# A change to a kernel

A Trainium2 kernel in raw Bass. Each change is traced through the code before it is run; then its result is given, and at the end why.

## The inputs

From the reference program:

~~~python
kernel_name = 'mk_adj_preln_d1_adj_r2_bc9330'
_drawn_inputs = setup_inputs
def setup_inputs(seed: int=0):
    np.random.seed(seed)
    _w = jnp.asarray
    def _rec_inputs():
        import jax
        import jax.numpy as jnp
        _gk = jax.random.key(seed)
        x = -0.0002928 + 1 * jax.random.normal(jax.random.fold_in(_gk, 1), (64, 128, 256), jnp.float32)
        _a = jax.random.bernoulli(jax.random.fold_in(_gk, 2), 0.125, (64, 128, 128))
        adj = _a.astype(jnp.int32)
        return (x, adj)
    x, adj = _rec_inputs()
    def _L0_gnn_setup():
        import jax, jax.numpy as jnp
        import numpy as np
        L = 3
        D = 256
        B, N = (8, 512)
        EPS = 1e-05
        def layernorm(x, gamma, beta):
            mu = jnp.mean(x, axis=-1, keepdims=True)
            var = jnp.var(x, axis=-1, keepdims=True)
            return (x - mu) * jax.lax.rsqrt(var + EPS) * gamma + beta
        key = jax.random.key(seed)
        ks = jax.random.split(key, 12)
        s = 1.0 / np.sqrt(D)
        node_features = jax.random.normal(ks[0], (B, N, D), dtype=jnp.float32)
        adjacency_matrix = jax.random.randint(ks[1], (B, N, N), 0, 2, dtype=jnp.int32)
        return {'node_features': node_features, 'adjacency_matrix': adjacency_matrix, 'attn_w': jax.random.normal(ks[2], (L, 2 * D), dtype=jnp.float32) * (1.0 / np.sqrt(2 * D)), 'attn_b': jax.random.normal(ks[3], (L,), dtype=jnp.float32) * 0.01, 'W1': jax.random.normal(ks[4], (L, D, 4 * D), dtype=jnp.float32) * s, 'b1': jnp.zeros((L, 4 * D), dtype=jnp.float32), 'W2': jax.random.normal(ks[5], (L, 4 * D, D), dtype=jnp.float32) * (1.0 / np.sqrt(4 * D)), 'b2': jnp.zeros((L, D), dtype=jnp.float32), 'g1': jnp.ones((L, D), dtype=jnp.float32), 'beta1': jnp.zeros((L, D), dtype=jnp.float32), 'g2': jnp.ones((L, D), dtype=jnp.float32), 'beta2': jnp.zeros((L, D), dtype=jnp.float32)}
    _L0_gnn_all = _L0_gnn_setup()
    _L0_gnn_in = {k: v for k, v in _L0_gnn_all.items() if k in ('attn_w', 'attn_b', 'W1', 'b1', 'W2', 'b2', 'g1', 'beta1', 'g2', 'beta2')}
    del _L0_gnn_all
    return {'x': x, 'adj': adj, 'L0_gnn_attn_w': _L0_gnn_in['attn_w'], 'L0_gnn_attn_b': _L0_gnn_in['attn_b'], 'L0_gnn_W1': _L0_gnn_in['W1'], 'L0_gnn_b1': _L0_gnn_in['b1'], 'L0_gnn_W2': _L0_gnn_in['W2'], 'L0_gnn_b2': _L0_gnn_in['b2'], 'L0_gnn_g1': _L0_gnn_in['g1'], 'L0_gnn_beta1': _L0_gnn_in['beta1'], 'L0_gnn_g2': _L0_gnn_in['g2'], 'L0_gnn_beta2': _L0_gnn_in['beta2']}
def setup_inputs(seed=0):
    import zlib
    import numpy as np
    out = dict(_drawn_inputs(seed))
    spreads = {'L0_gnn_b1': (0.0, 0.1),
     'L0_gnn_b2': (0.0, 0.1),
     'L0_gnn_g1': (1.0, 0.2),
     'L0_gnn_beta1': (0.0, 0.1),
     'L0_gnn_g2': (1.0, 0.2),
     'L0_gnn_beta2': (0.0, 0.1)}
    factors = {'L0_gnn_attn_b': 64.0}
    for name, (base, spread) in spreads.items():
        noise = np.random.default_rng([zlib.crc32(name.encode()), seed]).standard_normal(out[name].shape)
        drawn = base * np.exp(spread * noise) if base else spread * noise
        out[name] = jnp.asarray(drawn.astype(out[name].dtype))
    for name, factor in factors.items():
        out[name] = (out[name] * factor).astype(out[name].dtype)
    return out
~~~

## The kernel

This version passes the check below. Parts that the changes do not touch are left out, as marked.

~~~python
from contextlib import ExitStack
import concourse.bass as bass
from concourse import mybir
from concourse.alu_op_type import AluOpType as ALU
ACT = mybir.ActivationFunctionType
AX_X = mybir.AxisListType.X
F32 = mybir.dt.float32
F32R = mybir.dt.float32r
BF16 = mybir.dt.bfloat16
I32 = mybir.dt.int32
P = 128
GPI = 4
TOK = GPI * P
EPS = 1e-5
SLOPE = 0.2
BIG = 3.0e38
LAG = 2
def gnn_kernel(nc, x, adj, attn_w, attn_b, W1, b1, W2, b2, g1, beta1, g2, beta2, out):
    B, N, D = x.shape
    L, _, HID = W1.shape
    assert N == P and D % P == 0 and HID % P == 0 and B % GPI == 0
    ITEMS = B // GPI
    KD = D // P
    KH = HID // P
    BANKS = GPI * D // 512
    PER = GPI // BANKS
    STEPS = L * ITEMS
    assert KH % 4 == 0 and ITEMS % 2 == 0 and BANKS == 2 and KD == 2 and GPI * P == 512
    with ExitStack() as ctx:
        def sb(name, shape, dt=F32):
            return ctx.enter_context(nc.sbuf_tensor(name, shape, dt))
        def ps(name, shape):
            return ctx.enter_context(nc.psum_tensor(name, shape, F32))
        def sem(name):
            return ctx.enter_context(nc.semaphore(name))
        xs = sb("xs", [P, ITEMS, GPI, D])
        masked = sb("masked", [P, ITEMS, GPI, P], BF16)
        sij = sb("sij", [P, ITEMS, 2 * GPI])
        W1hi = sb("W1hi", [P, KD, HID], F32R)
        W1lo = sb("W1lo", [P, KD, HID], F32R)
        W2hi = sb("W2hi", [P, KH, D], F32R)
        W2lo = sb("W2lo", [P, KH, D], F32R)
        W1raw = sb("W1raw", [P, KD, HID])
        W2raw = sb("W2raw", [P, KH, D])
        aw = sb("aw", [P, L, 2, D])
# ... lines 46 to 59 stand in the diff
        eT = sb("eT", [P, GPI, P])
        tmax = sb("tmax", [P, GPI])
        negm = sb("negm", [P, GPI])
        den = sb("den", [P, GPI])
# ... lines 64 to 98 stand in the diff
        in_bn = sem("in_bn")
        in_mv = sem("in_mv")
        in_rs = sem("in_rs")
        in_nmr = sem("in_nmr")
# ... lines 103 to 109 stand in the diff
        t_ready = sem("t_ready")
        max_steps = sem("max_steps")
        exp_done = sem("exp_done")
        et_ready = sem("et_ready")
        et_copied = sem("et_copied")
        rden_ready = sem("rden_ready")
        agg_ready = sem("agg_ready")
        r_done = sem("r_done")
        bn1 = sem("bn1")
        mv1_done = sem("mv1_done")
# ... lines 120 to 127 stand in the diff
        w2_done = sem("w2_done")
        bn2 = sem("bn2")
        mv2_done = sem("mv2_done")
        f_free = sem("f_free")
        rs2_steps = sem("rs2_steps")
        x_done = sem("x_done")
        o_ready = sem("o_ready")
# ... lines 135 to 146 stand in the diff
                    body(l, 2 * j + head, 1)
                    body(l, 2 * j + head + 1, 0)
                for i in range(tail, ITEMS):
                    body(l, i, i % 2)
        def at(l, i, off):
            n = l * ITEMS + i + off
            if isinstance(n, int) and not 0 <= n < STEPS:
                return None
            return n
        def group(l, i, off):
            if isinstance(i, int):
                return (i + off) % ITEMS
# ... lines 159 to 212 stand in the diff
            nc.gpsimd.memset(ident[:, :], 0.0).then_inc(s_id, 1)
            nc.gpsimd.memset(mhalf[:, :], -0.5).then_inc(s_id, 1)
            nc.gpsimd.memset(epsc[:, :], EPS).then_inc(s_id, 1)
            pool.wait_ge(s_id, 3)
            nc.gpsimd.affine_select(out=ident[:, :], in_=ident[:, :], compare_op=ALU.not_equal, fill=1.0,
                                    base=0, pattern=[[-1, P]], channel_multiplier=1).then_inc(s_id, 1)
            def rstd(n, mv, mv_done, ve, rs, steps_sem):
                pool.wait_ge(mv_done, GPI * (n + 1))
                nc.gpsimd.tensor_tensor(ve[:, :], mv[:, :, 1], epsc[:, :], ALU.add).then_inc(steps_sem, 1)
                pool.wait_ge(steps_sem, 2 * n + 1)
                nc.gpsimd.tensor_tensor(rs[:, :], ve[:, :], mhalf[:, :], ALU.pow).then_inc(steps_sem, 1)
            def split_w1(l, c):
                cols = slice(c * P, (c + 1) * P)
                if l:
                    pool.wait_ge(u_ready, KH * (ITEMS * l - 1) + c + 1)
                nc.gpsimd.tensor_copy(W1hi[:, :, cols], W1raw[:, :, cols]).then_inc(w_hi, 1)
                pool.wait_ge(w_hi, 2 * (KH * l + c) + 1)
                nc.gpsimd.tensor_tensor(W1lo[:, :, cols], W1raw[:, :, cols], W1hi[:, :, cols].bitcast(F32),
                                        ALU.subtract).then_inc(w1_ready, 1)
            def split_w2(l, c):
                if l:
                    pool.wait_ge(w2_done, KH * (ITEMS * l - 1) + c + 1)
                nc.gpsimd.tensor_copy(W2hi[:, c, :], W2raw[:, c, :]).then_inc(w_hi, 1)
                pool.wait_ge(w_hi, 2 * (KH * l + c) + 2)
                nc.gpsimd.tensor_tensor(W2lo[:, c, :], W2raw[:, c, :], W2hi[:, c, :].bitcast(F32),
                                        ALU.subtract).then_inc(w2_ready, 1)
            def split_layer(l):
                pool.wait_ge(s_w1raw, 16 * (l + 1))
                pool.wait_ge(s_w2raw, 16 * (l + 1))
# ... lines 242 to 284 stand in the diff
                after(act, rden_ready, n)
                for q in range(GPI):
                    nc.scalar.activation(e[:, q, :], t[:, q, :], ACT.Exp, bias=negm[:, q:q + 1],
                                         accum_out=den[:, q:q + 1]).then_inc(exp_done, 1)
            def copy_eT(n):
# ... lines 290 to 301 stand in the diff
                after(act, glo_ready, m - 1)
                nc.scalar.activation(G[:, c % 2, :], U[:, c % 2, :], ACT.Gelu, bias=b1c[:, l, c:c + 1]).then_inc(gelu_done, 1)
# ... lines 304 to 320 stand in the diff
        @block.vector
# ... lines 322 to 385 stand in the diff
                for q in range(GPI):
                    nc.vector.scalar_tensor_tensor(
                        out=t[:, q, :], in0=T[:, 0, q * P:(q + 1) * P], scalar=ssc[:, p, q:q + 1],
                        in1=masked[:, g, q, :], op0=ALU.add, op1=ALU.add).then_inc(t_ready, 1)
                dve.wait_ge(t_ready, GPI * (n + 1))
                nc.vector.scalar_tensor_tensor(out=t[:, :, :], in0=t[:, :, :], scalar=SLOPE, in1=t[:, :, :],
                                               op0=ALU.mult, op1=ALU.max).then_inc(max_steps, 1)
                dve.wait_ge(max_steps, 3 * n + 1)
                nc.vector.tensor_reduce(tmax[:, :], t[:, :, :], AX_X, ALU.max).then_inc(max_steps, 1)
                dve.wait_ge(max_steps, 3 * n + 2)
                nc.vector.tensor_scalar(negm[:, :], tmax[:, :], -1.0, None, ALU.mult).then_inc(max_steps, 1)
            def reciprocal(n):
                dve.wait_ge(exp_done, GPI * (n + 1))
                nc.vector.reciprocal(rden[:, :], den[:, :]).then_inc(rden_ready, 1)
            def residual(n, g):
                dve.wait_ge(rden_ready, n + 1)
                after(dve, ht_psum, KD * n)
                for q in range(GPI):
                    dve.wait_ge(agg_ready, BANKS * n + q // PER + 1)
                    nc.vector.scalar_tensor_tensor(
                        out=r[:, q, :], in0=T[:, q // PER, (q % PER) * D:(q % PER + 1) * D],
                        scalar=rden[:, q:q + 1], in1=xs[:, g, q, :], op0=ALU.mult, op1=ALU.add).then_inc(r_done, 1)
            def statistics1(n):
                for q in range(GPI):
                    dve.wait_ge(r_done, GPI * n + q + 1)
                    nc.vector.bn_stats(st1[:, q, :], r[:, q, :]).then_inc(bn1, 1)
            def aggregate1(n):
                for q in range(GPI):
                    nc.vector.bn_aggr(mv1[:, q, :], st1[:, q, :]).then_inc(mv1_done, 1)
            def normalise1(n):
                dve.wait_ge(rs1_steps, 2 * n + 2)
                for q in range(GPI):
                    nc.vector.tensor_scalar(r[:, q, :], r[:, q, :], mv1[:, q, 0:1], rs1[:, q:q + 1],
                                            ALU.subtract, ALU.mult).then_inc(n1_done, 1)
# ... lines 420 to 431 stand in the diff
                after(dve, w2_done, m - 3)
                nc.vector.tensor_tensor(Glo[c % 4][:, :], G[:, c % 2, :], Ghi[c % 4][:, :].bitcast(F32),
                                        ALU.subtract).then_inc(glo_ready, 1)
            def f_of(p, q):
                return F[:, p, q // PER, (q % PER) * D:(q % PER + 1) * D]
            def statistics2(n, p):
                dve.wait_ge(w2_done, KH * (n + 1))
                for q in range(GPI):
                    nc.vector.bn_stats(st2[:, q, :], f_of(p, q)).then_inc(bn2, 1)
            def aggregate2(n):
                for q in range(GPI):
                    nc.vector.bn_aggr(mv2[:, q, :], st2[:, q, :]).then_inc(mv2_done, 1)
            def centre2(n, g, p, l):
                for q in range(GPI):
                    dve.wait_ge(mv2_done, GPI * n + q + 1)
                    nc.vector.scalar_tensor_tensor(out=xs[:, g, q, :], in0=f_of(p, q), scalar=mv2[:, q, 0:1],
                                                   in1=g2r[:, l, :], op0=ALU.subtract, op1=ALU.mult).then_inc(f_free, 1)
            def finish2(n, g, l):
                dve.wait_ge(rs2_steps, 2 * n + 2)
                for q in range(GPI):
# ... lines 452 to 509 stand in the diff
            dve.wait_ge(bn2, GPI * STEPS)
            aggregate2(last)
            centre2(last, ITEMS - 1, last % 2, L - 1)
            finish2(last, ITEMS - 1, L - 1)
        @block.tensor
# ... lines 515 to 528 stand in the diff
            def aggregate(n, g):
                pe.wait_ge(et_copied, n + 1)
                pe.wait_ge(t_ready, GPI * (n + 1))
                for q in range(GPI):
                    last = nc.tensor.matmul(T[:, q // PER, (q % PER) * D:(q % PER + 1) * D], eT[:, q, :],
                                            xs[:, g, q, :], start=True, stop=True, skip_group_check=True)
                    if q % PER == PER - 1:
                        last.then_inc(agg_ready, 1)
            def transpose_h(n):
                pe.wait_ge(n1_done, GPI * (n + 1))
                for k in range(KD):
                    for q in range(GPI):
                        last = nc.tensor.transpose(T[:, k, q * P:(q + 1) * P], r[:, q, k * P:(k + 1) * P], ident[:, :])
                    last.then_inc(ht_psum, 1)
            def w1(n, p, l, c, first):
                m = KH * n + c
# ... lines 545 to 551 stand in the diff
                for at_, (w, h, k) in enumerate(pairs):
                    last = nc.tensor.matmul(U[:, c % 2, :], w[:, k, cols], h[:, k, :],
                                            start=(at_ == 0), stop=(at_ == len(pairs) - 1))
# ... lines 555 to 571 stand in the diff
                    pe.wait_ge(w2_ready, KH * l + c + 1)
                pe.wait_ge(gelu_done, 2 * m + 2)
                pe.wait_ge(glo_ready, m + 1)
                for q in range(GPI):
                    toks = slice(q * P, (q + 1) * P)
                    dst = F[:, p, q // PER, (q % PER) * D:(q % PER + 1) * D]
                    for g, w in ((Ghi[c % 4], W2hi), (Ghi[c % 4], W2lo), (Glo[c % 4], W2hi)):
                        last = nc.tensor.matmul(dst, g[:, toks], w[:, c, :], start=False, stop=(c == KH - 1),
# ... lines 580 to 586 stand in the diff
            transpose_h(0)
            sj_rows(1, 1)
            def body(l, i, p):
                n, nxt, far, prev = at(l, i, 0), at(l, i, 1), at(l, i, 2), at(l, i, -1)
                first = isinstance(i, int) and i == 0
                for c in range(KH):
                    w1(n, p, l, c, first)
                    if c < LAG:
                        if prev is not None:
# ... lines 596 to 611 stand in the diff
                w2(STEPS - 1, (STEPS - 1) % 2, L - 1, c, False)
_INS = ['x', 'adj', 'L0_gnn_attn_w', 'L0_gnn_attn_b', 'L0_gnn_W1', 'L0_gnn_b1', 'L0_gnn_W2', 'L0_gnn_b2',
        'L0_gnn_g1', 'L0_gnn_beta1', 'L0_gnn_g2', 'L0_gnn_beta2']
_OUTS = [((64, 128, 256), 'float32')]
def kernel(**inputs):
    import numpy as _np
    import concourse.bacc as _bacc
    from concourse import mybir as _mybir
    from concourse.bass_utils import run_bass_kernel_spmd as _run
    nc = _bacc.Bacc("TRN2", target_bir_lowering=False, num_devices=1)
    arrays, args = {}, []
    for name in _INS:
        a = _np.ascontiguousarray(inputs[name])
        arrays[f"in_{name}_dram"] = a
        args.append(nc.dram_tensor(f"in_{name}_dram", a.shape, _mybir.dt.from_np(a.dtype), kind="ExternalInput").ap())
    for i, (shape, dtype) in enumerate(_OUTS):
        dt = _mybir.dt.from_np(_np.dtype(dtype))
        args.append(nc.dram_tensor(f"out_{i}_dram", shape, dt, kind="ExternalOutput").ap())
# ... lines 630 to 632 left out
~~~

## The check

Each version is built for the chip and then run in the instruction-level simulator with its race detector on. The run must end, and the outputs must be finite and agree with the reference within bounds. A version can fail by a data race, a semaphore race, a deadlock, NaN or inf, wrong values, a read of memory that it has not written, or a refusal by the build. The simulator fills memory that was never written with NaN and refuses most reads of bytes that still belong to an earlier tile.

## Change 1, to the kernel above

~~~diff
--- before.py
+++ after.py
@@ -46,14 +46,13 @@
         ab = sb("ab", [P, L])
         g2r = sb("g2r", [P, L, D])
         be2r = sb("be2r", [P, L, D])
-        b2s = sb("b2s", [P, L, D], F32R)
         b1c = sb("b1c", [P, L, KH])
         g1c = sb("g1c", [P, L, KD])
         be1c = sb("be1c", [P, L, KD])
+        b2c = sb("b2c", [P, L, KD])
         ident = sb("ident", [P, P])
-        identr = sb("identr", [P, P], F32R)
-        ones = sb("ones", [P, P], F32R)
-        xin = sb("xin", [P, 2, GPI, D])
+        xin = sb("xin", [P, GPI, D])
+        adjin = sb("adjin", [P, GPI, P], I32)
         ssc = sb("ssc", [P, 2, 2 * GPI])
         t = sb("t", [P, GPI, P])
         e = sb("e", [P, GPI, P])
@@ -64,35 +63,40 @@
         rden = sb("rden", [P, GPI])
         r = sb("r", [P, GPI, D])
         hT = sb("hT", [P, KD, TOK])
+        hTb = sb("hTb", [P, KD, TOK])
         Hhi = [sb(f"Hhi{b}", [P, KD, TOK], F32R) for b in range(2)]
         Hlo = [sb(f"Hlo{b}", [P, KD, TOK], F32R) for b in range(2)]
         G = sb("G", [P, 2, TOK])
         Ghi = [sb(f"Ghi{b}", [P, TOK], F32R) for b in range(4)]
         Glo = [sb(f"Glo{b}", [P, TOK], F32R) for b in range(4)]
         junk = sb("junk", [P, 2, D], BF16)
+        st0 = sb("st0", [P, GPI, 6])
         st1 = sb("st1", [P, GPI, 6])
         st2 = sb("st2", [P, GPI, 6])
+        mv0 = sb("mv0", [P, GPI, 2])
         mv1 = sb("mv1", [P, GPI, 2])
         mv2 = sb("mv2", [P, GPI, 2])
+        ve0 = sb("ve0", [P, GPI])
         ve1 = sb("ve1", [P, GPI])
         ve2 = sb("ve2", [P, GPI])
+        rs0 = sb("rs0", [P, GPI])
         rs1 = sb("rs1", [P, GPI])
         rs2 = sb("rs2", [P, GPI])
-        nmr = sb("nmr", [P, 2, GPI])
+        nmr = sb("nmr", [P, GPI])
         mhalf = sb("mhalf", [P, GPI])
         epsc = sb("epsc", [P, GPI])
         U = ps("U", [P, 2, 512])
         F = ps("F", [P, 2, BANKS, 512])
         T = ps("T", [P, 2, 512])
         s_const = sem("s_const")
+        s_const2 = sem("s_const2")
         s_w1raw = sem("s_w1raw")
         s_w2raw = sem("s_w2raw")
-        s_xin = [sem(f"s_xin{b}") for b in range(2)]
-        s_adj = [sem(f"s_adj{b}") for b in range(2)]
+        s_xin = sem("s_xin")
+        s_adj = sem("s_adj")
         s_out = sem("s_out")
         s_id = sem("s_id")
-        s_prep = sem("s_prep")
-        s_b2z = sem("s_b2z")
+        s_b2 = sem("s_b2")
         w1_ready = sem("w1_ready")
         w2_ready = sem("w2_ready")
         w_hi = sem("w_hi")
@@ -103,7 +107,9 @@
         x0_done = sem("x0_done")
         mask_done = sem("mask_done")
         mask_ready = sem("mask_ready")
+        dots0_done = sem("dots0_done")
         dots_done = sem("dots_done")
+        s0_ready = sem("s0_ready")
         s_ready = sem("s_ready")
         s_copied = sem("s_copied")
         sjb_ready = sem("sjb_ready")
@@ -120,8 +126,9 @@
         rs1_steps = sem("rs1_steps")
         n1_done = sem("n1_done")
         ht_psum = sem("ht_psum")
-        ht_full = sem("ht_full")
-        h_split = sem("h_split")
+        h_act = sem("h_act")
+        h_lo = sem("h_lo")
+        f_open = sem("f_open")
         u_ready = sem("u_ready")
         gelu_done = sem("gelu_done")
         glo_ready = sem("glo_ready")
@@ -135,12 +142,11 @@
         x_g = x.rearrange("(i q) n d -> i n q d", q=GPI)
         out_g = out.rearrange("(i q) n d -> i n q d", q=GPI)
         adj_g = adj.rearrange("(i q) n m -> i n q m", q=GPI)
-        adjin = [e[:, :, :].bitcast(I32), eT[:, :, :].bitcast(I32)]
-        CONSTS = 9
+        CONSTS = 6
         def steps(engine, body):
             for l in range(L):
                 head = 3 if l == 0 else 1
-                tail = ITEMS - 1 if l < L - 1 else ITEMS - 3
+                tail = ITEMS - 3 if l in (0, L - 1) else ITEMS - 1
                 for i in range(head):
                     body(l, i, i % 2)
                 with engine.Fori(0, (tail - head) // 2) as j:
@@ -159,54 +165,50 @@
             return i + off if off < 2 else (i + off) % ITEMS
         def layer(l, i, off):
             return (l * ITEMS + i + off) // ITEMS if isinstance(i, int) else l
+        def has_features(l, i):
+            return l == 0 and (not isinstance(i, int) or i + 3 < ITEMS)
         def after(engine, semaphore, value):
             if not isinstance(value, int) or value > 0:
                 engine.wait_ge(semaphore, value)
         block = ctx.enter_context(nc.Block())
         @block.sync
         def _(sp):
+            def load(n):
+                if not (isinstance(n, int) and n == 0):
+                    sp.wait_ge(x0_done, GPI * n)
+                    sp.wait_ge(mask_done, n)
+                sp.dma_start(xin[:, :, :], x_g[n, :, :, :]).then_inc(s_xin, 16)
+                sp.dma_start(adjin[:, :, :], adj_g[n, :, :, :]).then_inc(s_adj, 16)
+            load(0)
             sp.dma_start(aw[:, :, :, :].rearrange("p l a d -> p (l a d)"),
                          attn_w.rearrange("l a -> (l a)").partition_broadcast(P)).then_inc(s_const, 16)
             sp.dma_start(ab[:, :], attn_b.partition_broadcast(P)).then_inc(s_const, 16)
-            def load(j, b):
-                if not (isinstance(j, int) and j == 0):
-                    sp.wait_ge(x0_done, GPI * (2 * j + b - 1))
-                    sp.wait_ge(mask_done, 2 * j + b - 1)
-                sp.dma_start(xin[:, b, :, :], x_g[2 * j + b, :, :, :]).then_inc(s_xin[b], 16)
-                sp.dma_start(adjin[b], adj_g[2 * j + b, :, :, :]).then_inc(s_adj[b], 16)
-            load(0, 0)
-            load(0, 1)
+            for dst, src in ((g1c, g1), (be1c, beta1), (b2c, b2), (b1c, b1)):
+                sp.dma_start(dst[:, :, :], src.rearrange("l (k p) -> p l k", p=P),
+                             allow_slow_non_contiguous=True).then_inc(s_const, 16)
+            load(1)
             sp.dma_start(W1raw[:, :, :], W1[0].rearrange("(k p) f -> p k f", p=P)).then_inc(s_w1raw, 16)
             sp.dma_start(W2raw[:, :, :], W2[0].rearrange("(c p) d -> p c d", p=P)).then_inc(s_w2raw, 16)
-            for row in (0, 32):
-                sp.dma_start(r[row:row + 1, 0:L, :], b2.unsqueeze(0)).then_inc(s_const, 16)
-            sp.dma_start(g2r[:, :, :].rearrange("p l d -> p (l d)"),
-                         g2.rearrange("l d -> (l d)").partition_broadcast(P)).then_inc(s_const, 16)
-            sp.dma_start(be2r[:, :, :].rearrange("p l d -> p (l d)"),
-                         beta2.rearrange("l d -> (l d)").partition_broadcast(P)).then_inc(s_const, 16)
-            sp.dma_start(b1c[:, :, :], b1.rearrange("l (c p) -> p l c", p=P), allow_slow_non_contiguous=True).then_inc(s_const, 16)
-            sp.dma_start(g1c[:, :, :], g1.rearrange("l (k p) -> p l k", p=P), allow_slow_non_contiguous=True).then_inc(s_const, 16)
-            sp.dma_start(be1c[:, :, :], beta1.rearrange("l (k p) -> p l k", p=P), allow_slow_non_contiguous=True).then_inc(s_const, 16)
-            with sp.Fori(1, ITEMS // 2) as j:
-                load(j, 0)
-                load(j, 1)
-            for l in range(1, L):
+            for dst, src in ((g2r, g2), (be2r, beta2)):
+                sp.dma_start(dst[:, :, :].rearrange("p l d -> p (l d)"),
+                             src.rearrange("l d -> (l d)").partition_broadcast(P)).then_inc(s_const2, 16)
+            with sp.Fori(2, ITEMS) as n:
+                load(n)
+            def load_weights(l):
                 sp.wait_ge(w1_ready, KH * l)
                 sp.wait_ge(w2_ready, KH * l)
                 sp.dma_start(W1raw[:, :, :], W1[l].rearrange("(k p) f -> p k f", p=P)).then_inc(s_w1raw, 16)
                 sp.dma_start(W2raw[:, :, :], W2[l].rearrange("(c p) d -> p c d", p=P)).then_inc(s_w2raw, 16)
+            for l in range(1, L):
+                load_weights(l)
             sp.wait_ge(x0_done, GPI * ITEMS)
-            for b in range(2):
-                sp.dma_start(xin[:, b, :, :], x_g[b, :, :, :]).then_inc(s_xin[b], 16)
-            def store(j, b):
-                sp.wait_ge(o_ready, 2 * j + b + 1)
-                sp.dma_start(out_g[2 * j + b, :, :, :], xs[:, 2 * j + b, :, :]).then_inc(s_out, 16)
-            with sp.Fori(0, ITEMS // 2 - 1) as j:
-                for b in range(2):
-                    store(j, b)
-                    sp.dma_start(xin[:, b, :, :], x_g[2 * j + b + 2, :, :, :]).then_inc(s_xin[b], 16)
-            store(ITEMS // 2 - 1, 0)
-            store(ITEMS // 2 - 1, 1)
+            sp.dma_start(xin[:, :, :], x_g[0, :, :, :]).then_inc(s_xin, 16)
+            with sp.Fori(0, ITEMS - 1) as g:
+                sp.wait_ge(o_ready, g + 1)
+                sp.dma_start(xin[:, :, :], x_g[g + 1, :, :, :]).then_inc(s_xin, 16)
+                sp.dma_start(out_g[g, :, :, :], xs[:, g, :, :]).then_inc(s_out, 16)
+            sp.wait_ge(o_ready, ITEMS)
+            sp.dma_start(out_g[ITEMS - 1, :, :, :], xs[:, ITEMS - 1, :, :]).then_inc(s_out, 16)
             sp.wait_ge(s_out, 16 * ITEMS)
         @block.gpsimd
         def _(pool):
@@ -242,43 +244,36 @@
                 for c in range(KH):
                     split_w1(l, c)
                     split_w2(l, c)
-            def input_rstd(j, b):
-                if not (isinstance(j, int) and j == 0):
-                    pool.wait_ge(x0_done, GPI * (2 * j + b - 1))
-                rstd(2 * j + b, (mv1, mv2)[b], in_mv, (ve1, ve2)[b], (rs1, rs2)[b], in_rs)
-            input_rstd(0, 0)
-            input_rstd(0, 1)
-            with pool.Fori(1, ITEMS // 2) as j:
-                input_rstd(j, 0)
-                input_rstd(j, 1)
+            rstd(0, mv0, in_mv, ve0, rs0, in_rs)
+            rstd(1, mv0, in_mv, ve0, rs0, in_rs)
+            rstd(0, mv1, mv1_done, ve1, rs1, rs1_steps)
+            rstd(2, mv0, in_mv, ve0, rs0, in_rs)
             split_layer(0)
-            rstd(0, mv1, mv1_done, ve1, rs1, rs1_steps)
-            def output(n, g, p):
+            def output(n, g):
                 pool.wait_ge(x_done, GPI * (n + 1))
-                pool.wait_ge(s_xin[p], 16 * (ITEMS // 2) + 8 * (g + 2 - p))
-                nc.gpsimd.tensor_tensor(xs[:, g, :, :], xs[:, g, :, :], xin[:, p, :, :], ALU.add).then_inc(o_ready, 1)
+                pool.wait_ge(s_xin, 16 * (ITEMS + g + 1))
+                nc.gpsimd.tensor_tensor(xs[:, g, :, :], xs[:, g, :, :], xin[:, :, :], ALU.add).then_inc(o_ready, 1)
             def body(l, i, p):
+                if has_features(l, i):
+                    rstd(i + 3, mv0, in_mv, ve0, rs0, in_rs)
                 if at(l, i, 1) is not None:
                     rstd(at(l, i, 1), mv1, mv1_done, ve1, rs1, rs1_steps)
                 if at(l, i, -1) is not None:
                     rstd(at(l, i, -1), mv2, mv2_done, ve2, rs2, rs2_steps)
                     if layer(l, i, -1) == L - 1:
-                        output(at(l, i, -1), group(l, i, -1), 1 - p)
+                        output(at(l, i, -1), group(l, i, -1))
                 if isinstance(i, int) and i == ITEMS - 1 and l < L - 1:
                     split_layer(l + 1)
             steps(pool, body)
             rstd(STEPS - 1, mv2, mv2_done, ve2, rs2, rs2_steps)
-            output(STEPS - 1, ITEMS - 1, (STEPS - 1) % 2)
+            output(STEPS - 1, ITEMS - 1)
         @block.scalar
         def _(act):
-            def features(i, b):
-                act.wait_ge(in_nmr, i + 1)
-                for q in range(GPI):
-                    nc.scalar.activation(xs[:, i, q, :], xin[:, b, q, :], ACT.Relu, bias=nmr[:, b, q:q + 1],
-                                         scale=(rs1, rs2)[b][:, q:q + 1]).then_inc(x0_done, 1)
-            with act.Fori(0, ITEMS // 2) as j:
-                features(2 * j, 0)
-                features(2 * j + 1, 1)
+            def features(n):
+                act.wait_ge(in_nmr, n + 1)
+                for q in range(GPI):
+                    nc.scalar.activation(xs[:, n, q, :], xin[:, q, :], ACT.Relu, bias=nmr[:, q:q + 1],
+                                         scale=rs0[:, q:q + 1]).then_inc(x0_done, 1)
             def exps(n):
                 act.wait_ge(max_steps, 3 * (n + 1))
                 after(act, et_ready, n)
@@ -290,12 +285,15 @@
                 act.wait_ge(et_ready, n + 1)
                 after(act, agg_ready, BANKS * n)
                 nc.scalar.copy(eT[:, :, :], T[:, 1, :].rearrange("p (q j) -> p q j", q=GPI)).then_inc(et_copied, 1)
-            def affine_h(n, l):
-                after(act, h_split, 2 * KD * n)
+            def affine_h(n, l, p):
+                after(act, h_lo, KD * n)
+                after(act, u_ready, KH * (n - 1))
+                after(act, f_open, n)
                 for k in range(KD):
                     act.wait_ge(ht_psum, KD * n + k + 1)
-                    nc.scalar.activation(hT[:, k, :], T[:, k, :], ACT.Identity, bias=be1c[:, l, k:k + 1],
-                                         scale=g1c[:, l, k:k + 1]).then_inc(ht_full, 1)
+                    for dst, bias in ((hT, be1c), (Hhi[p], be1c), (hTb, b2c)):
+                        nc.scalar.activation(dst[:, k, :], T[:, k, :], ACT.Identity, bias=bias[:, l, k:k + 1],
+                                             scale=g1c[:, l, k:k + 1]).then_inc(h_act, 1)
             def gelu(n, l, c):
                 m = KH * n + c
                 act.wait_ge(u_ready, m + 1)
@@ -304,17 +302,23 @@
                 after(act, w2_done, m - 3)
                 nc.scalar.activation(Ghi[c % 4][:, :], U[:, c % 2, :], ACT.Gelu, bias=b1c[:, l, c:c + 1]).then_inc(gelu_done, 1)
             act.wait_ge(s_const, 16 * CONSTS)
+            act.wait_ge(s_b2, 1)
+            features(0)
             exps(0)
+            features(1)
             copy_eT(0)
-            affine_h(0, 0)
+            features(2)
             exps(1)
+            affine_h(0, 0, 0)
             def body(l, i, p):
                 for c in range(KH):
                     gelu(at(l, i, 0), l, c)
-                    if c == 0 and at(l, i, 1) is not None:
+                    if c == 1 and at(l, i, 1) is not None:
                         copy_eT(at(l, i, 1))
+                    if c == 4 and has_features(l, i):
+                        features(i + 3)
                     if c == 5 and at(l, i, 1) is not None:
-                        affine_h(at(l, i, 1), layer(l, i, 1))
+                        affine_h(at(l, i, 1), layer(l, i, 1), 1 - p)
                     if c == 7 and at(l, i, 2) is not None:
                         exps(at(l, i, 2))
             steps(act, body)
@@ -322,64 +326,56 @@
         def _(dve):
             dve.wait_ge(s_id, 4)
             dve.wait_ge(s_const, 16 * CONSTS)
-            nc.vector.tensor_copy(identr[:, :], ident[:, :]).then_inc(s_prep, 1)
-            nc.vector.tensor_scalar(ones[:, :], ident[:, :], 0.0, 1.0, ALU.mult, ALU.add).then_inc(s_prep, 1)
-            nc.vector.tensor_scalar(b2s[:, :, :], aw[:, :, 0, :], 0.0, 0.0, ALU.mult, ALU.mult).then_inc(s_prep, 1)
-            dve.wait_ge(s_prep, 3)
-            for row in (0, 32):
-                nc.vector.tensor_copy(b2s[row:row + 1, :, :], r[row:row + 1, 0:L, :]).then_inc(s_prep, 1)
-            dve.wait_ge(s_prep, 5)
-            nc.vector.tensor_tensor(b2s[32:33, :, :], r[32:33, 0:L, :], b2s[32:33, :, :].bitcast(F32),
-                                    ALU.subtract).then_inc(s_prep, 1)
-            def dots(m, g, l):
-                for a in range(2):
-                    for q in range(GPI):
-                        if a * GPI + q >= 2:
-                            dve.wait_ge(dots_done, 2 * GPI * m + a * GPI + q - 1)
-                        nc.vector.scalar_tensor_tensor(
-                            out=junk[:, q % 2, :], in0=xs[:, g, q, :], scalar=1.0, in1=aw[:, l, a, :], op0=ALU.mult,
-                            op1=ALU.mult, accum_out=sij[:, g, a * GPI + q:a * GPI + q + 1]).then_inc(dots_done, 1)
-                dve.wait_ge(dots_done, 2 * GPI * (m + 1))
-                nc.vector.tensor_scalar(sij[:, g, 0:GPI], sij[:, g, 0:GPI], ab[:, l:l + 1], None,
-                                        ALU.add).then_inc(s_ready, 1)
-            def statistics(i, j, b):
-                dve.wait_ge(s_xin[b], 16 * (j + 1))
-                for q in range(GPI):
-                    nc.vector.bn_stats((st1, st2)[b][:, q, :], xin[:, b, q, :]).then_inc(in_bn, 1)
-                dve.wait_ge(s_adj[b], 16 * (j + 1))
-                dve.wait_ge(in_bn, GPI * (i + 1))
+            nc.vector.tensor_tensor(b2c[:, :, :], b2c[:, :, :], be1c[:, :, :], ALU.add).then_inc(s_b2, 1)
+            def dots(m, g, l, a, done, ready):
+                for q in range(GPI):
+                    if a * GPI + q >= 2:
+                        dve.wait_ge(done, 2 * GPI * m + a * GPI + q - 1)
+                    nc.vector.scalar_tensor_tensor(
+                        out=junk[:, q % 2, :], in0=xs[:, g, q, :], scalar=1.0, in1=aw[:, l, a, :], op0=ALU.mult,
+                        op1=ALU.mult, accum_out=sij[:, g, a * GPI + q:a * GPI + q + 1]).then_inc(done, 1)
+                if a == 1:
+                    dve.wait_ge(done, 2 * GPI * (m + 1))
+                    nc.vector.tensor_scalar(sij[:, g, 0:GPI], sij[:, g, 0:GPI], ab[:, l:l + 1], None,
+                                            ALU.add).then_inc(ready, 1)
+            def statistics0(n):
+                dve.wait_ge(s_xin, 16 * (n + 1))
+                for q in range(GPI):
+                    nc.vector.bn_stats(st0[:, q, :], xin[:, q, :]).then_inc(in_bn, 1)
+            def aggregate0(n):
+                for q in range(GPI):
+                    nc.vector.bn_aggr(mv0[:, q, :], st0[:, q, :]).then_inc(in_mv, 1)
+            def minus_mean(n):
+                dve.wait_ge(in_rs, 2 * n + 2)
+                nc.vector.scalar_tensor_tensor(out=nmr[:, :], in0=mv0[:, :, 0], scalar=-1.0, in1=rs0[:, :],
+                                               op0=ALU.mult, op1=ALU.mult).then_inc(in_nmr, 1)
+            def mask(n):
+                dve.wait_ge(s_adj, 16 * (n + 1))
                 nc.vector.scalar_tensor_tensor(
-                    out=masked[:, i, :, :], in0=adjin[b], scalar=-1.0,
+                    out=masked[:, n, :, :], in0=adjin[:, :, :], scalar=-1.0,
                     in1=ident[:, :].unsqueeze(1).broadcast_to([P, GPI, P]), op0=ALU.mult,
                     op1=ALU.is_ge).then_inc(mask_done, 1)
-                for q in range(GPI):
-                    nc.vector.bn_aggr((mv1, mv2)[b][:, q, :], (st1, st2)[b][:, q, :]).then_inc(in_mv, 1)
-            def minus_mean(i, b):
-                dve.wait_ge(mask_done, i + 1)
-                nc.vector.tensor_scalar(masked[:, i, :, :], masked[:, i, :, :], -BIG, None, ALU.mult).then_inc(mask_ready, 1)
-                dve.wait_ge(in_rs, 2 * i + 2)
-                nc.vector.scalar_tensor_tensor(out=nmr[:, b, :], in0=(mv1, mv2)[b][:, :, 0], scalar=-1.0,
-                                               in1=(rs1, rs2)[b][:, :],
-                                               op0=ALU.mult, op1=ALU.mult).then_inc(in_nmr, 1)
-            def input_dots(i):
-                dve.wait_ge(x0_done, GPI * (i + 1))
-                dots(i, i, 0)
-            statistics(0, 0, 0)
-            minus_mean(0, 0)
-            with dve.Fori(0, ITEMS // 2 - 1) as j:
-                for b in range(2):
-                    i = 2 * j + b
-                    statistics(i + 1, j + b, 1 - b)
-                    input_dots(i)
-                    minus_mean(i + 1, 1 - b)
-            statistics(ITEMS - 1, ITEMS // 2 - 1, 1)
-            input_dots(ITEMS - 2)
-            minus_mean(ITEMS - 1, 1)
-            input_dots(ITEMS - 1)
-            def copy_s(n, g, p):
-                dve.wait_ge(s_ready, n + 1)
+            def scale_mask(n):
+                dve.wait_ge(mask_done, n + 1)
+                nc.vector.tensor_scalar(masked[:, n, :, :], masked[:, n, :, :], -BIG, None, ALU.mult).then_inc(mask_ready, 1)
+            def features(n):
+                statistics0(n)
+                dve.wait_ge(in_bn, GPI * (n + 1))
+                aggregate0(n)
+                mask(n)
+                minus_mean(n)
+                scale_mask(n)
+            def first_dots(n, a):
+                if a == 0:
+                    dve.wait_ge(x0_done, GPI * (n + 1))
+                dots(n, n, 0, a, dots0_done, s0_ready)
+            def copy_s(n, g, p, l):
+                if l == 0:
+                    dve.wait_ge(s0_ready, n + 1)
+                else:
+                    dve.wait_ge(s_ready, n - ITEMS + 1)
                 after(dve, t_ready, GPI * (n - 1))
-                nc.vector.tensor_copy(ssc[:, p, :], sij[:, g, :]).then_inc(s_copied, 1)
+                nc.vector.tensor_scalar(ssc[:, p, :], sij[:, g, :], 1.0, None, ALU.mult).then_inc(s_copied, 1)
             def scores(n, g, p):
                 dve.wait_ge(sjb_ready, n + 1)
                 after(dve, exp_done, GPI * n)
@@ -420,12 +416,9 @@
             def split_h(n, p):
                 after(dve, u_ready, KH * (n - 1))
                 for k in range(KD):
-                    dve.wait_ge(ht_full, KD * n + k + 1)
-                    nc.vector.tensor_copy(Hhi[p][:, k, :], hT[:, k, :]).then_inc(h_split, 1)
-                for k in range(KD):
-                    dve.wait_ge(h_split, 2 * KD * n + k + 1)
+                    dve.wait_ge(h_act, 3 * (KD * n + k) + 2)
                     nc.vector.tensor_tensor(Hlo[p][:, k, :], hT[:, k, :], Hhi[p][:, k, :].bitcast(F32),
-                                            ALU.subtract).then_inc(h_split, 1)
+                                            ALU.subtract).then_inc(h_lo, 1)
             def split_g(n, c):
                 m = KH * n + c
                 dve.wait_ge(gelu_done, 2 * m + 2)
@@ -452,58 +445,89 @@
                     dve.wait_ge(f_free, GPI * n + q + 1)
                     nc.vector.scalar_tensor_tensor(out=xs[:, g, q, :], in0=xs[:, g, q, :], scalar=rs2[:, q:q + 1],
                                                    in1=be2r[:, l, :], op0=ALU.mult, op1=ALU.add).then_inc(x_done, 1)
-            def next_dots(n, g, l):
+            def next_dots(n, g, l, a):
                 if l + 1 < L:
                     dve.wait_ge(x_done, GPI * (n + 1))
-                    dots(n + ITEMS, g, l + 1)
-            copy_s(0, 0, 0)
+                    dots(n, g, l + 1, a, dots_done, s_ready)
+            features(0)
+            first_dots(0, 0)
+            first_dots(0, 1)
+            copy_s(0, 0, 0, 0)
             scores(0, 0, 0)
+            features(1)
             reciprocal(0)
             residual(0, 0)
             statistics1(0)
             dve.wait_ge(bn1, GPI)
             aggregate1(0)
+            first_dots(1, 0)
+            first_dots(1, 1)
+            copy_s(1, 1, 1, 0)
             normalise1(0)
+            features(2)
             split_h(0, 0)
-            copy_s(1, 1, 1)
             scores(1, 1, 1)
+            dve.wait_ge(s_const2, 16 * 2)
             def body(l, i, p):
                 n, nxt, far, prev = at(l, i, 0), at(l, i, 1), at(l, i, 2), at(l, i, -1)
+                feat = i + 3 if has_features(l, i) else None
+                first_far = l == 0 and (not isinstance(i, int) or i + 2 < ITEMS)
                 for c in range(KH):
+                    if c == 2 and feat is not None:
+                        dve.wait_ge(in_bn, GPI * (feat + 1))
                     if c == 3 and nxt is not None:
                         dve.wait_ge(bn1, GPI * (nxt + 1))
                     if c == 4 and prev is not None:
                         dve.wait_ge(bn2, GPI * (prev + 1))
                     split_g(n, c)
-                    if c == 3 and nxt is not None:
-                        aggregate1(nxt)
-                    if c == 4 and prev is not None:
-                        aggregate2(prev)
-                    if c == 0 and nxt is not None:
-                        reciprocal(nxt)
-                    if c == 1 and nxt is not None:
-                        residual(nxt, group(l, i, 1))
-                    if c == 2 and nxt is not None:
-                        statistics1(nxt)
-                    if c == 3 and prev is not None:
-                        statistics2(prev, 1 - p)
+                    if c == 0:
+                        if nxt is not None:
+                            reciprocal(nxt)
+                        if first_far:
+                            first_dots(far, 0)
+                    if c == 1 and feat is not None:
+                        statistics0(feat)
+                    if c == 2:
+                        if feat is not None:
+                            aggregate0(feat)
+                        if nxt is not None:
+                            residual(nxt, group(l, i, 1))
+                            statistics1(nxt)
+                    if c == 3:
+                        if nxt is not None:
+                            aggregate1(nxt)
+                        if prev is not None:
+                            statistics2(prev, 1 - p)
+                        if feat is not None:
+                            minus_mean(feat)
                     if c == 4:
+                        if prev is not None:
+                            aggregate2(prev)
                         if nxt is not None:
                             normalise1(nxt)
                         if prev is not None:
                             centre2(prev, group(l, i, -1), 1 - p, layer(l, i, -1))
-                    if c == 5 and prev is not None:
-                        finish2(prev, group(l, i, -1), layer(l, i, -1))
+                        if first_far:
+                            first_dots(far, 1)
+                    if c == 5:
+                        if far is not None:
+                            copy_s(far, group(l, i, 2), p, 0 if first_far else 1)
+                        if prev is not None:
+                            finish2(prev, group(l, i, -1), layer(l, i, -1))
+                        if feat is not None:
+                            mask(feat)
                     if c == 6:
                         if nxt is not None:
                             split_h(nxt, 1 - p)
-                        if far is not None:
-                            copy_s(far, group(l, i, 2), p)
+                        if feat is not None:
+                            scale_mask(feat)
+                        if prev is not None:
+                            next_dots(prev, group(l, i, -1), layer(l, i, -1), 0)
                     if c == 7:
-                        if prev is not None:
-                            next_dots(prev, group(l, i, -1), layer(l, i, -1))
                         if far is not None:
                             scores(far, group(l, i, 2), p)
+                        if prev is not None:
+                            next_dots(prev, group(l, i, -1), layer(l, i, -1), 1)
             steps(dve, body)
             last = STEPS - 1
             statistics2(last, last % 2)
@@ -515,14 +539,14 @@
         def _(pe):
             def sj_rows(n, p):
                 pe.wait_ge(s_copied, n + 1)
-                after(pe, ht_full, KD * (n - 1) + 1)
+                after(pe, h_act, 3 * KD * (n - 1) + 3)
                 for q in range(GPI):
                     last = nc.tensor.transpose(T[:, 0, q * P:(q + 1) * P],
                                                ssc[:, p, GPI + q:GPI + q + 1].to_broadcast([P, P]), ident[:, :])
                 last.then_inc(sjb_ready, 1)
             def transpose_e(n):
                 pe.wait_ge(exp_done, GPI * (n + 1))
-                after(pe, ht_full, KD * n)
+                after(pe, h_act, 3 * KD * n)
                 for q in range(GPI):
                     last = nc.tensor.transpose(T[:, 1, q * P:(q + 1) * P], e[:, q, :], ident[:, :])
                 last.then_inc(et_ready, 1)
@@ -545,7 +569,8 @@
                 if first:
                     pe.wait_ge(w1_ready, KH * l + c + 1)
                 if c == 0:
-                    pe.wait_ge(h_split, 2 * KD * (n + 1))
+                    pe.wait_ge(h_act, 3 * KD * (n + 1))
+                    pe.wait_ge(h_lo, KD * (n + 1))
                 after(pe, gelu_done, 2 * (m - 1))
                 cols = slice(c * P, (c + 1) * P)
                 pairs = [(w, h, k) for w, h in ((W1hi, Hhi[p]), (W1hi, Hlo[p]), (W1lo, Hhi[p])) for k in range(KD)]
@@ -555,17 +580,13 @@
                 last.then_inc(u_ready, 1)
             def open_f(n, p):
                 after(pe, f_free, GPI * (n - 1))
-                for bank in range(BANKS):
-                    nc.tensor.matmul(F[:, p, bank, :].rearrange("p (a d) -> p a d", a=PER), ones[:, :],
-                                     b2s[:, layer_of[0], :].unsqueeze(1).broadcast_to([P, PER, D]),
-                                     start=True, stop=False, skip_group_check=True)
                 for q in range(GPI):
                     for k in range(KD):
-                        for h in (Hhi[p], Hlo[p]):
-                            c0 = (q % PER) * D + k * P
-                            nc.tensor.matmul(F[:, p, q // PER, c0:c0 + P], h[:, k, q * P:(q + 1) * P], identr[:, :],
-                                             start=False, stop=False, skip_group_check=True)
-            layer_of = [0]
+                        c0 = (q % PER) * D + k * P
+                        last = nc.tensor.matmul(F[:, p, q // PER, c0:c0 + P], hTb[:, k, q * P:(q + 1) * P], ident[:, :],
+                                                is_transpose=True, start=(q % PER == 0 and k == 0), stop=False,
+                                                skip_group_check=True)
+                last.then_inc(f_open, 1)
             def w2(n, p, l, c, first):
                 m = KH * n + c
                 if first:
@@ -580,7 +601,6 @@
                                                 skip_group_check=True)
                 last.then_inc(w2_done, 1)
             pe.wait_ge(s_id, 4)
-            pe.wait_ge(s_prep, 6)
             sj_rows(0, 0)
             transpose_e(0)
             aggregate(0, 0)
@@ -596,16 +616,15 @@
                             w2(prev, 1 - p, layer(l, i, -1), KH - LAG + c, False)
                     else:
                         if c == LAG:
-                            layer_of[0] = l
                             open_f(n, p)
                         w2(n, p, l, c - LAG, first)
-                    if c == 0 and nxt is not None:
+                    if c == 1 and nxt is not None:
                         transpose_e(nxt)
-                    if c == 1 and nxt is not None:
+                    if c == 2 and nxt is not None:
                         aggregate(nxt, group(l, i, 1))
                     if c == 5 and nxt is not None:
                         transpose_h(nxt)
-                    if c == 7 and far is not None:
+                    if c == 6 and far is not None:
                         sj_rows(far, p)
             steps(pe, body)
             for c in range(KH - LAG, KH):
~~~

### Trace

1. Hunks in order.
- Buffers: `b2s`, `identr`, `ones` go; `b2c`, `adjin`, `hTb`, `st0`, `mv0`, `ve0`, `rs0` come; `xin` and `nmr` lose one buffer.
- Semaphores: `s_const2`, `s_b2`, `dots0_done`, `s0_ready`, `h_act`, `h_lo`, `f_open` come; `s_prep`, `s_b2z`, `ht_full`, `h_split` go; `s_xin`, `s_adj` become single.
- `steps`: `tail` is `ITEMS - 3` for layers 0 and L-1. `has_features` is new.
- Sync: `load(n)` is single-buffered; constants split over `s_const` (6) and `s_const2` (2).
- Pool: input `rstd` calls are interleaved; `output` waits on the single `s_xin`.
- ACT: `features(n)` moves into the steps; `affine_h` writes `hT`, `Hhi`, `hTb`; the prologue is reordered.
- DVE: `dots` splits in halves; feature work is interleaved; `split_h` makes only `Hlo`; the prologue is reordered.
- PE: waits move to `h_act`/`h_lo`; `open_f` transposes `hTb` into F; `transpose_e`, `aggregate`, `sj_rows` shift place.

2. Input loading. Does overwriting single `xin` race its readers? `load(n)` waits `x0_done >= 4n` and `mask_done >= n`. For n=1 that is 4 and 1; for n=15 it is 60 and 15. ACT's `features(n-1)` reads `xin` last and waits `in_nmr`, which follows DVE's `bn_stats` through the pool. The writer is ordered after both. Only one `s_xin` DMA is in flight in this stretch, so the warning in the Trainium skill's DMA page about two in-flight DMAs sharing a semaphore does not bite. Counts: 6 transfers on `s_const` (`aw`, `ab`, four columns) match `CONSTS = 6`; `g2r` and `be2r` match `16 * 2`.

3. `rs0`, `nmr` and `mv0` single buffers. Can `rstd(1, mv0, ...)` overwrite `rs0` while `features(0)` reads it? It waits `in_mv >= 8`, which needs `statistics0(1)`, which needs `s_xin >= 32`, which needs `load(1)` after `x0_done >= 4`. The chain passes through the reader, so this closes.

4. Loop ranges, with ITEMS = 64/4 = 16. Layer 0: head 0..2, loop 3..12 in five trips, then 13, 14, 15. Symbolic `i` reaches 12, giving feature 15; `i = 13` gives 16 and is refused by `i + 3 < ITEMS`. `first_far` holds to i=13 (far=15); i=14 gives far=16, which waits `s_ready >= 1`, produced by `next_dots(0, ...)` in body 1. Consistent.

5. `hTb` and F. `b2c` becomes b2 + beta1, and ACT waits `s_b2` before use. `affine_h(n)` waits `f_open >= n`, so the transposes of step n-1 have read `hTb`. Does F accumulate correctly? Each bank holds PER = 2 groups of 256 columns; `start=(q % PER == 0 and k == 0)` makes only the first of four transposes clear the bank. The others find clear bits and overwrite. The Trainium skill's PSUM page says an fp32 transpose set the bits on its own outputs, so later `w2` matmuls with `start=False` add. The transposes' operands are fp32 throughout. This closes.

6. Prologue, traced on each engine. The first ACT lines after the constants read:
`features(0)`, `exps(0)`, `features(1)`, `copy_eT(0)`, `features(2)`, `exps(1)`, `affine_h(0, 0, 0)`.
DVE reads: `features(0)`, both `first_dots(0, ...)`, `copy_s(0...)`, `scores(0...)`, `features(1)`, `reciprocal(0)`, `residual(0, 0)`, `statistics1(0)`, `aggregate1(0)`, both `first_dots(1, ...)`, `copy_s(1...)`, `normalise1(0)`, `features(2)`, `split_h(0, 0)`, `scores(1, 1, 1)`.
Pool: `rstd(0, mv0)`, `rstd(1, mv0)`, `rstd(0, mv1)`, `rstd(2, mv0)`.

7. Trips up to `features(2)`. DVE `features(0)` needs `in_rs >= 2`; the pool gives it. `scores(0)` needs `sjb_ready >= 1`; PE `sj_rows(0, 0)` gives it after `s_copied >= 1`. `max_steps` reaches 3 and ACT `exps(0)` runs. DVE `features(1)` raises `in_nmr` to 2, so ACT `features(1)` and `copy_eT(0)` run. PE `aggregate(0, 0)` follows `et_copied >= 1`, and DVE reaches `aggregate1(0)`. The pool's third call raises `rs1_steps` to 2, and `normalise1(0)` runs. DVE `features(2)` needs `load(2)`, that is `x0_done >= 8` and `mask_done >= 2`, both met; the pool's fourth call serves it. ACT `features(2)` runs at `in_nmr >= 3`. Nothing blocks so far.

8. Next on ACT is `exps(1)`. Its first wait is `act.wait_ge(max_steps, 3 * (n + 1))`, so `max_steps >= 6`. Who raises it past 3? The three `.then_inc(max_steps, 1)` lines all stand in DVE `scores`; only `scores(0)` has run, so the value is 3. The next three come from `scores(1, 1, 1)`.

9. Next on DVE is `split_h(0, 0)`, which stands before `scores(1, 1, 1)`. `after(dve, u_ready, KH * (n - 1))` has a negative value and is skipped. Then `dve.wait_ge(h_act, 3 * (KD * n + k) + 2)` with n=0, k=0 asks for `h_act >= 2`. The sole producer of `h_act` is `affine_h`, with `.then_inc(h_act, 1)` on ACT, and its first call is `affine_h(0, 0, 0)`, after `exps(1)`. The value is 0.

10. Could anything get past? ACT waits for DVE's `scores(1)`; DVE waits for ACT's `affine_h(0)`. Each stands behind the other's blocked wait on its own in-order stream. PE does not help: `transpose_h(0)` finishes and raises `ht_psum`, but ACT has not reached `affine_h`. PE's `sj_rows(1, 1)` waits `after(pe, h_act, 3 * KD * (n - 1) + 3)`, which for n=1 is 3, so `sjb_ready` stays 1 as well. Even with DVE's order exchanged, `scores(1)` would need `sjb_ready >= 2` and hence `h_act >= 3`. In the earlier version `affine_h(0, 0)` stood ahead of `exps(1)`, and that cycle was absent. The only printed increments of `h_act` and `max_steps` are those named, and the prologue lists are fully printed on ACT and DVE.

11. Remaining places, briefly. In `split_h`, `Hlo` reads `hT` and `Hhi` after ACT's second increment for that k. `junk` reuse between the split halves is held by `done` at 8m+3, 8m+4 and so on. `scale_mask` precedes `scores` with several same-engine waits between. No earlier fault turned up.

12. Weighing. The circular wait of steps 8 to 10 holds on every schedule and comes before any step body on ACT or DVE. Steps 2 to 5 and 11 found no earlier race, NaN or refusal. The forecast is a deadlock in the prologue: ACT at `exps(1)` on `max_steps >= 6`, DVE at `split_h(0, 0)` on `h_act >= 2`, and PE at `sj_rows(1, 1)` on `h_act >= 3`.

Verdict before the run: it deadlocks (chance of passing: 2 in 100).

### Result

The version deadlocked.

~~~text
DeadlockException: Deadlock detected!
simulate(): machine quiescent with 27 timeline(s) still parked — deadlock:
  core 0 I-204: parked on SemWait { wait: SyncWait { sync_type: semaphore, id: 113, ant_name: Some("in_mv"), wait_mode: sem_ge_imm, wait_value: Some(16), wait_reg: None }, receive_overhead_ns: 35 }
  core 0 I-2240: parked on SemWait { wait: SyncWait { sync_type: semaphore, id: 138, ant_name: Some("h_act"), wait_mode: sem_ge_imm, wait_value: Some(2), wait_reg: None }, receive_overhead_ns: 7 }
[cut]
~~~

## Trying a fix

Steps 8 to 10 found this fault. The message's `h_act` wait for 2 is DVE's in `split_h(0, 0)`; `in_mv` for 16 is the pool's `rstd(3, mv0, ...)`, a consequence. The message is cut before ACT's wait. `affine_h(0, 0, 0)` must precede `exps(1)` on ACT.

~~~diff
--- before.py
+++ after.py
@@ -309,6 +309,6 @@
             copy_eT(0)
             features(2)
+            affine_h(0, 0, 0)
             exps(1)
-            affine_h(0, 0, 0)
             def body(l, i, p):
                 for c in range(KH):
~~~

`affine_h(0, 0, 0)` needs only `ht_psum`, which PE's `transpose_h(0)` gives after `normalise1(0)`. Its six increments release `split_h(0, 0)` and `sj_rows(1, 1)`, then `scores(1, 1, 1)` and `exps(1)`. No count or buffer changes. The bodies' waits appear to close too, with `features(i + 3)`, `affine_h` and `exps` each behind producers of earlier slots or of the same slot. The remaining risk is a hidden fault in the transposes opening `F` or in left-out lines, so a pass is likely. Chance of passing: 86 in 100.

The patched version passed the check.

The run confirms that exchanging the two ACT calls removes the deadlock; the patched version was not run on a chip. The patch cures the fault and keeps every part of the change. It puts `exps(1)` behind all six increments of `affine_h(0, 0, 0)`. PE's `sj_rows(1, 1)` asks for three of them, and DVE's `split_h(0, 0)`, which stands before `scores(1, 1, 1)`, asks for five, so only the sixth is an order that the other streams did not already ask for. The printed step bodies show no other place to mend.

## Why change 1 failed

The deciding rule comes from the code: each engine's stream is in order, so a call whose increments another engine needs must not stand behind a wait for work that stands behind that need on the other engine. Before the change, DVE's `split_h(0, 0)` also depended on ACT, through `ht_full`; the ACT order alone kept the prologue free of the cycle. A chip would hang too (not run); the Trainium skill's page on hangs lists unsatisfiable semaphore waits as a cause.

The trace in hindsight. The forecast was right, and steps 8 to 10 decided it; they hold. Recounted: `tail` 13 gives five trips, over `i` 3 to 12; `load(2)` needs `x0_done` 8; four transposes fill a bank; the `junk` waits 8m+3 and 8m+4 agree. Step 10's remark that exchanging DVE's order alone would not help also holds. The result settles the DVE wait; the patched version, which differs from the failing one only in the ACT order, supports the closings of steps 2 to 5 for the simulator. Step 11's `scale_mask` remark was loosely argued.

To carry over. When a software-pipelined prologue is reordered on any engine, or a producer moves from one engine to another, list each engine's prologue calls in order and check that every wait's increment stands ahead of any wait that depends on it.
